# A change to a kernel

A Trainium2 kernel in raw Bass. Each change is traced through the code before it is run; then its result is given, and at the end why.

## The inputs

From the reference program:

~~~python
kernel_name = 'mk_conv_seq_d4_conv_nchw256_r4_f172ab'
~~~

The reference program's inputs, by name, type and shape:

~~~text
x: float32 [8, 64, 16, 16]
L0_conv_Wq: float32 [8, 64]
L0_conv_bq: float32 [8]
L0_conv_Wk: float32 [8, 64]
L0_conv_bk: float32 [8]
L0_conv_Wv: float32 [32, 64]
L0_conv_bv: float32 [32]
L0_conv_Wo: float32 [64, 32]
L0_conv_bo: float32 [64]
L0_conv_gamma: float32 [1]
L1_conv_Wq: float32 [8, 64]
L1_conv_bq: float32 [8]
L1_conv_Wk: float32 [8, 64]
L1_conv_bk: float32 [8]
L1_conv_Wv: float32 [64, 64]
L1_conv_bv: float32 [64]
L2_conv_gamma0: float32 [64]
L2_conv_beta0: float32 [64]
L2_conv_w0: float32 [64, 64, 3, 3]
L2_conv_gamma1: float32 [64]
L2_conv_beta1: float32 [64]
L2_conv_w1: float32 [64, 64, 3, 3]
L3_conv_weight: float32 [4, 4, 16]
L3_conv_bias: float32 [4, 16]
~~~

## The kernel

This version passes the check below. Parts that the changes do not touch are left out, as marked.

~~~python
from contextlib import ExitStack
import concourse.bass as bass
import numpy as np
from concourse import mybir
F32 = mybir.dt.float32
F16 = mybir.dt.float16
BF16 = mybir.dt.bfloat16
U32 = mybir.dt.uint32
ALU = mybir.AluOpType
ACT = mybir.ActivationFunctionType
AX = mybir.AxisListType
P = 128
B, C, H, W = 8, 64, 16, 16
G = 2
PAIRS = B // G
N = H * W
CH = N // P
FREE = PAIRS * N
LAYERS = 2
ITERS = LAYERS * PAIRS
CQ = C // 8
# ... lines 22 to 29 stand in the diff
Q = 4
CJ = C // Q
# ... lines 32 to 44 stand in the diff
K_FIRST = K_MH + 1
K_AVG = K_FIRST
K_DIF = K_AVG + P
K_REP = K_DIF + P
K_ONES = K_REP + P
K_MASKJ = K_ONES + P
K_MASKF = K_MASKJ + C
# ... lines 52 to 60 stand in the diff
    same_g = part[:, None] // C == part[None, :] // C
    k = np.zeros((P, K_COLS), np.float32)
    k[:, K_ID:K_ID + P] = np.eye(P)
# ... lines 64 to 67 left out
    k[:, K_MASKJ:K_MASKJ + C] = part[:, None] % CJ == part[None, :C] % CJ
    k[:, K_MASKF:K_MASKF + P] = same_g & (part[:, None] % CJ == part[None, :] % CJ)
    k[:, K_HOT:K_HOT + Q] = (part[:, None] % C) // CJ == np.arange(Q)
    k[:C, K_EPSN:K_EPSN + C] = BN_EPS * NTOT * np.eye(C)
# ... lines 72 to 79 stand in the diff
            return ctx.enter_context(nc.sbuf_tensor(name, shape, dt))
        def sem(name):
            return ctx.enter_context(nc.semaphore(name))
        xs = [sb(f"x{n}", [P, FREE]) for n in range(LAYERS + 1)]
# ... lines 84 to 110 stand in the diff
        var = [sb(f"var{n}", [P, 1]) for n in range(2)]
        rstd = [sb(f"rstd{n}", [P, 1]) for n in range(2)]
        bn_s = [sb(f"bn_s{n}", [P, 1]) for n in range(2)]
# ... lines 114 to 129 left out
        cov_q = sb("cov_q", [C, Q, Q + 1])
# ... lines 131 to 140 left out
        prod = sb("prod", [P, Q, Q])
        coef = sb("coef", [P, Q])
        placed = sb("placed", [P, G, Q, CJ])
# ... lines 144 to 153 stand in the diff
        pb_yt = banks[4:6]
# ... lines 155 to 178 stand in the diff
        sign_out, taps_out = sem("sign_out"), sem("taps_out")
        wabs_out, e_mm = sem("wabs_out"), sem("e_mm")
        bn_v = sem("bn_v")
        comb_mm = sem("comb_mm")
        var_out, rstd_out, bn_out = sem("var_out"), sem("rstd_out"), sem("bn_out")
        act_out, hi0_out, hi1_out, lo_out = sem("act_out"), sem("hi0_out"), sem("hi1_out"), sem("lo_out")
# ... lines 185 to 191 stand in the diff
        fw_out, fin_mm, stored = sem("fw_out"), sem("fin_mm"), sem("stored")
        bias_mm, bias_out = sem("bias_mm"), sem("bias_out")
        res_act, res_dve = sem("res_act"), sem("res_dve")
        ones_set, dmean_out, warm_set = sem("ones_set"), sem("dmean_out"), sem("warm_set")
        hot = kst[:, K_HOT:K_HOT + Q]
        block = ctx.enter_context(nc.Block())
        def x_of(i):
            lay, b = divmod(i, PAIRS)
            return xs[lay][:, b * N:(b + 1) * N]
# ... lines 201 to 205 left out
        def mixed(i):
            return pb_pv[:, 0:N] if i < ITERS - 1 else pb_v[:, 0:N]
        def lanes(g):
# ... lines 209 to 214 stand in the diff
            return ap.rearrange("p (r w) -> p r w", r=H)
        @block.sync
# ... lines 217 to 229 stand in the diff
            for k in range(PAIRS):
                sp.wait_ge((res_act, res_dve)[k % 2], k // 2 + 1)
                sp.dma_start(out[:, quarter(k)], res[:, quarter(k)]).then_inc(stored, 16)
            sp.wait_ge(stored, 16 * PAIRS)
# ... lines 234 to 258 stand in the diff
                pool.wait_ge(sign_out, n + 1)
                pool.wait_ge(pow2_out, n + 1)
                nc.gpsimd.tensor_scalar(taps[n][:], sign[n][:], bn_t[n][:, 2:3], 1.0,
                                        ALU.mult, ALU.mult).then_inc(taps_out, 1)
                pool.wait_ge(var_out, n + 1)
                nc.gpsimd.tensor_tensor(rstd[n][:], var[n][:], mh, ALU.pow).then_inc(rstd_out, 1)
            pool.wait_ge(piv_in, 1)
# ... lines 266 to 297 stand in the diff
                    act.wait_ge(total_out, 4 * i + 4)
                    nc.scalar.activation(lntot[:, i % 2, :], total[:, i % 2, :], ACT.Ln).then_inc(ln_out, 1)
            def exps(i):
                if i >= 2:
                    act.wait_ge(pv_mm, i - 1)
                for g in range(G):
                    act.wait_ge(t_mm, 2 * i + g + 1)
                    nc.scalar.activation(probs[:, i % 2, g], pb_t[g][:].rearrange("p (t n) -> p t n", t=CH),
                                         ACT.Exp).then_inc(exp_out, 1)
            def shift_rows(i):
# ... lines 308 to 327 stand in the diff
                    act.wait_ge(cw_in[n], 16)
                    nc.scalar.activation(sign[n][:], cw[n][:], ACT.Sign).then_inc(sign_out, 1)
            for n in range(2):
                if n == 1:
                    act.wait_ge(stats_out, 1)
                    nc.scalar.activation(z0[:], pb_conv[0][0][:, 0:N], ACT.Identity).then_inc(z0_out, 1)
                act.wait_ge(bn_out, n + 1)
                for q in range(PAIRS):
# ... lines 336 to 341 left out
                    if q == 0:
                        act.wait_ge(pads_set, 4)
                        rows = lanes(0)
                        nc.scalar.activation(padded(conv_in[n][0], rows, q), img(src[rows]), ACT.Relu,
                                             scale=bn_s[n][rows], bias=bn_b[n][rows]).then_inc(hi0_out, 1)
                    else:
                        nc.scalar.activation(act32[:, quarter(q)], src, ACT.Relu, scale=bn_s[n][:],
                                             bias=bn_b[n][:]).then_inc(act_out, 1)
                    rows = lanes(1)
# ... lines 351 to 355 left out
            for q in range(1, PAIRS):
                nc.scalar.activation(xc[:, quarter(q)], xs[LAYERS][:, quarter(q)], ACT.Identity,
                                     bias=npre[:]).then_inc(xc_out, 1)
            act.wait_ge(ones_set, 1)
            for q in range(PAIRS):
                act.wait_ge(yt_mm, q + 1)
                nc.scalar.activation(yt[:, 2 * q:2 * q + 2, :, 0:C],
                                     pb_yt[q % 2][:, 0:2 * P].rearrange("p (k g c) -> p k g c", k=2, g=G),
                                     ACT.Identity).then_inc(yt_out, 1)
            for j in range(Q - 1):
# ... lines 366 to 368 left out
                nc.scalar.activation(own[:, j + 1:j + 2], tt[:, j, j:j + 1], ACT.Identity, scale=hot[:, j:j + 1],
                                     bias=own[:, j:j + 1] if j else 0.0).then_inc(own_out, 1)
            act.wait_ge(bias_out, 1)
            for q in range(0, PAIRS, 2):
                act.wait_ge(fin_mm, q + 1)
                nc.scalar.activation(res[:, quarter(q)], pb_out[q][:, 0:N], ACT.Identity,
                                     bias=bias3[:]).then_inc(res_act, 1)
        @block.tensor
        def _(pe):
            mm = nc.tensor.matmul
            ident = kst[:, K_ID:K_ID + P]
            def value_weights():
                pe.wait_ge(vo0_in, 16)
                pe.wait_ge(prm_in, 16)
                mm(pb_e[:, 0:P], aw[0:C, A_V0:A_V0 + P], aw[0:C, A_O0:A_O0 + P], start=True, stop=True)
                mm(pb_e[:, P:P + 1], aw[0:C, A_O0:A_O0 + P], prm[0:C, P_BV0:P_BV0 + 1],
                   start=True, stop=True).then_inc(wv0_mm, 1)
            def keep_warm(count, bank=pb_warm):
                for _ in range(count):
# ... lines 388 to 406 stand in the diff
                for t in range(CH):
                    last = mm(pb_v[:, t * P:(t + 1) * P], x_of(i)[:, t * P:(t + 1) * P], wv,
# ... lines 409 to 454 stand in the diff
                    pe.wait_ge(rows_out, ITERS)
                for g in range(G):
                    pe.wait_ge(exp_out, 2 * i + g + 1)
                    for t in range(CH):
                        last = mm(mixed(i)[g * C:(g + 1) * C], vt[:, i % 2, t, g * C:(g + 1) * C],
                                  probs[:, i % 2, g, t, :], start=(t == 0), stop=(t == CH - 1))
                last.then_inc(pv_mm, 1)
            pe.wait_ge(warm_set, 1)
            keep_warm(WARM_START[0], pb_t[0])
# ... lines 464 to 496 stand in the diff
                   stop=True).then_inc(comb_mm, 1)
            def conv_taps(n, q, some):
                for k in some:
                    dy, dx = divmod(k, 3)
                    for g in range(G):
                        last = mm(img(pb_conv[n][q][lanes(g), 0:N]), taps[n][:, k, :],
                                  conv_in[n][g][:, q, dy:dy + H, dx:dx + W],
                                  start=(k == 0), stop=(k == TAPS - 1))
                if k == TAPS - 1:
                    last.then_inc(conv_mm, 1)
# ... lines 507 to 509 left out
            def transposed(q):
# ... lines 511 to 513 left out
                for k in range(2):
                    col = (2 * q + k) * P
                    last = nc.tensor.transpose(pb_yt[q % 2][:, k * P:(k + 1) * P], yc[:, col:col + P], ident)
                last.then_inc(yt_mm, 1)
            def gram(q):
                pe.wait_ge(yt_out, q + 1)
                for k in range(2 * q, 2 * q + 2):
                    for g in range(G):
                        last = mm(pb_gram[0:C, 0:C + 1], yt[:, k, g, 0:C], yt[:, k, g, :], start=False,
# ... lines 523 to 531 left out
            for n in range(2):
                last = mm(pb_mean[:, n:n + 1], kst[:, K_ONES:K_ONES + P], wabs[n][:],
# ... lines 534 to 548 left out
            mm(pb_small[:, 0:1], kst[:, K_AVG:K_AVG + P], mv[2][:, 0:1], start=True, stop=True).then_inc(comb_mm, 1)
# ... lines 550 to 561 left out
            gram(2)
            gram(3)
# ... lines 564 to 570 stand in the diff
            pe.wait_ge(dmean_out, 1)
            mix_w = final_w[:].rearrange("p g q j -> p (g q j)")
            mm(pb_bias[:, 1:2], mix_w, dmean[:], start=True, stop=True).then_inc(bias_mm, 1)
            for q in range(PAIRS):
                mm(pb_out[q][:, 0:N], mix_w, yc[:, quarter(q)], start=True, stop=True).then_inc(fin_mm, 1)
        @block.vector
        def _(dve):
            ve = nc.vector
            steps = [0]
            def step(ins):
                ins.then_inc(dve_step, 1)
                steps[0] += 1
                dve.wait_ge(dve_step, steps[0])
            ve.memset(warm[:].bitcast(U32), 0).then_inc(warm_set, 1)
            dve.wait_ge(prm_in, 16)
            def power_of_two(n):
                t, col = bn_t[n], (P_BNG0, P_BNG1)[n]
                step(ve.tensor_reduce(t[:, 0:1], prm[:, col:col + 2], AX.X, ALU.max, apply_absolute_value=True))
                step(ve.tensor_scalar(t[:, 1:2], t[:, 0:1], 1e-30, 1.0 / FP16_ROOM, ALU.max, ALU.mult))
                step(ve.tensor_scalar(t[:, 2:3].bitcast(U32), t[:, 1:2].bitcast(U32), 0x7F800000, None,
                                      ALU.bitwise_and))
                ve.reciprocal(t[:, 3:4], t[:, 2:3]).then_inc(pow2_out, 1)
                dve.wait_ge(pow2_out, n + 1)
                step(ve.tensor_scalar(t[:, 4:6], prm[:, col:col + 2], t[:, 3:4], None, ALU.mult))
            def layer_constant():
                dve.wait_ge(wv0_set, 1)
                ve.tensor_scalar(const0[:], pb_e[:, P:P + 1], prm[:, P_BO:P_BO + 1],
                                 prm[:, P_GAMMA:P_GAMMA + 1], ALU.add, ALU.mult).then_inc(const0_set, 1)
# ... lines 599 to 602 left out
            def maxima(i, g):
                if i >= 2:
                    dve.wait_ge(shift_out, i - 1)
                dve.wait_ge(s_mm, 2 * i + g + 1)
# ... lines 607 to 649 stand in the diff
                const = const0[:] if lay == 0 else prm[:, P_BV1:P_BV1 + 1]
                cols = slice(b * N, (b + 1) * N)
                ve.scalar_tensor_tensor(xs[lay + 1][:, cols], mixed(i), const, xs[lay][:, cols],
                                        ALU.add, ALU.add).then_inc(x_out, 1)
# ... lines 654 to 699 stand in the diff
            statistics(3)
            dve.wait_ge(kst_in, 16)
            def parts(n, q):
# ... lines 703 to 713 left out
                for g, hi_out in enumerate((hi0_out, hi1_out)):
                    dve.wait_ge(hi_out, n * PAIRS + q + 1)
                    ve.tensor_tensor(padded(conv_in[n][g], lanes(1 - g), q),
                                     img(act32[lanes(g), quarter(q)]), padded(conv_in[n][g], lanes(g), q),
                                     ALU.subtract).then_inc(lo_out, 1)
            for n in range(2):
# ... lines 720 to 744 left out
                dve.wait_ge(pads_set, 4)
# ... lines 746 to 755 left out
            ve.tensor_scalar(yc[:, first], yc[:, first], npre[:], None, ALU.add).then_inc(yc_out, 1)
            for q in range(1, PAIRS):
                dve.wait_ge(conv_mm, PAIRS + q + 1)
                dve.wait_ge(xc_out, q)
                ve.scalar_tensor_tensor(yc[:, quarter(q)], pb_conv[1][q][:, 0:N], emean[:, 1:2],
                                        xc[:, quarter(q)], ALU.mult, ALU.add).then_inc(yc_out, 1)
            dve.wait_ge(gram_mm, 1)
            step(ve.tensor_tensor(gmask[:].rearrange("p q j -> p (q j)"), pb_gram[0:C, 0:C],
                                  kst[0:C, K_MASKJ:K_MASKJ + C], ALU.mult))
            ve.tensor_copy(cov[:, Q:Q + 1], pb_gram[0:C, C:C + 1]).then_inc(cov_out, 1)
            step(ve.tensor_reduce(cov[:, 0:Q], gmask[:], AX.X, ALU.add))
            dve.wait_ge(cov_out, 1)
# ... lines 768 to 774 stand in the diff
            step(ve.tensor_tensor(dd[:], means[:].unsqueeze(2).to_broadcast([P, Q, Q]),
                                  means[:].unsqueeze(1).to_broadcast([P, Q, Q]), ALU.mult))
            step(ve.tensor_tensor(tt[:, :, 0:Q], rep[:, :, 0:Q], dd[:], ALU.subtract))
            for j in range(Q - 1):
                left, rows = Q - 1 - j, 2 * Q - 1 - j
                ve.reciprocal(inv[:, j:j + 1], tt[:, j, j:j + 1]).then_inc(inv_out, 1)
                dve.wait_ge(inv_out, j + 1)
                col = tt[:, j:j + 1, j + 1:].to_broadcast([P, left, rows])
# ... lines 783 to 789 left out
            ve.tensor_scalar(dpiv[:], tt[:, end, end:end + 1], hot[:, end:], own[:, end:end + 1],
                             ALU.mult, ALU.add).then_inc(piv_in, 1)
# ... lines 792 to 795 left out
            ve.tensor_scalar(dmean[:], pb_bias[:, 0:1], -2.0 / NTOT, None,
                             ALU.mult).then_inc(dmean_out, 1)
# ... lines 798 to 801 left out
            ve.tensor_scalar(final_w[:], placed[:], piv[:], None, ALU.mult).then_inc(fw_out, 1)
            dve.wait_ge(bias_mm, 1)
            ve.tensor_scalar(bias3[:], pb_bias[:, 1:2], prm[:, P_BIAS3:P_BIAS3 + 1], None,
                             ALU.add).then_inc(bias_out, 1)
            dve.wait_ge(bias_out, 1)
            for q in range(1, PAIRS, 2):
                dve.wait_ge(fin_mm, q + 1)
                ve.tensor_scalar(res[:, quarter(q)], pb_out[q][:, 0:N], bias3[:], None,
                                 ALU.add).then_inc(res_dve, 1)
def kernel(**inputs):
# ... lines 812 to 815 left out
        return np.concatenate([m, m], axis=0)
    def diagonal(m, rows=C):
        out = np.zeros((P, P), m.dtype)
        out[0:m.shape[0], 0:m.shape[1]] = m
# ... lines 820 to 845 stand in the diff
                      (P_BNB0, "L2_conv_beta0"), (P_BNG1, "L2_conv_gamma1"), (P_BNB1, "L2_conv_beta1")):
        params[:, col] = halves(a[name])
    params[:, P_BIAS3] = halves(a["L3_conv_bias"].reshape(C))
    w3 = a["L3_conv_weight"].transpose(2, 1, 0).reshape(CJ, Q * Q)
    params[:, P_W3:P_W3 + Q * Q] = np.concatenate([w3] * (G * Q), axis=0)
    conv_w = [halves(a[f"L2_conv_w{n}"].reshape(C, C, TAPS).transpose(1, 2, 0).reshape(C, TAPS * C))
# ... lines 852 to 865 stand in the diff
~~~

## The check

Each version is built for the chip and then run in the instruction-level simulator with its race detector on. The run must end, and the outputs must be finite and agree with the reference within bounds. A version can fail by a data race, a semaphore race, a deadlock, NaN or inf, wrong values, a read of memory that it has not written, or a refusal by the build. The simulator fills memory that was never written with NaN and refuses most reads of bytes that still belong to an earlier tile. The race detector takes semaphore waits and drains, with what follows from them, as order. Queue order serves between TensorE's matmuls and transposes, except in the row-tile case below; on another engine it does not order a compute instruction's write after an earlier compute instruction's read, whatever the distance. It also counts as data races, when nothing orders them, two engines on one PSUM bank and 32-partition quadrant, reads included; two matmuls from different row tiles of one tiling mode into one bank and quadrant; and two Pool instructions in which different Q7 cores both read or both write the same 16 partitions, the cores being counted from each operand's start partition. A wait on an engine's compute instruction covers its earlier compute instructions. Most reads of SBUF or PSUM bytes last written under another tensor's name are refused, padding included.

## Change 1, to the kernel above

~~~diff
--- before.py
+++ after.py
@@ -22,8 +22,9 @@
 CV = C // 2
 PARTS = ((0, 0), (0, 1), (1, 0), (1, 1), (0, 2), (2, 0), (1, 2), (2, 1))
 SPLIT = 3
-DEPTH = 4
-DVE_RESTS, DVE_PARTS = 1, 2
+BLOCK = 32
+PART_ROWS = (0, 64, 96)
+DVE_PAIRS = 1
 TAPS = 9
 WP = W + 2
 HALF = 512
@@ -32,13 +33,13 @@
 NTOT = B * N
 BN_EPS = 1e-5
 WARM = (4, 13, 2, 14, 3, 15)
-WARM_START = (6, 2, 3, 3)
-WARM_ATTENTION = (1, 2, 6, 2)
+WARM_START = (6, 2, 2, 3, 2, 2)
+WARM_ATTENTION = (1, 1, 4, 2)
 E_SQUARE_MIN = 1e-37
 FP16_ROOM = 128.0
-(P_BQ0, P_BK0, P_BQ1, P_BK1, P_GAMMA, P_BO, P_BV0, P_BV1, P_BNG0, P_BNB0, P_BNG1, P_BNB1,
- P_BIAS3, P_MQ1, P_MQ2, P_MK1, P_MK2) = range(17)
-P_W3 = 17
+(P_BQK0, P_BQK1, P_GAMMA, P_BO, P_BV0, P_BV1, P_BNG0, P_BNB0, P_BNG1, P_BNB1,
+ P_BIAS3) = range(11)
+P_W3 = 11
 P_COLS = P_W3 + Q * Q
 K_ID = 0
 K_MH = K_ID + P
@@ -52,9 +53,8 @@
 K_HOT = K_MASKF + P
 K_EPSN = K_HOT + Q
 K_COLS = K_EPSN + C + 1
-SHIFTS = SPLIT * G * CH
-A_Q0, A_K0, A_V0, A_O0, A_Q1, A_K1, A_V1 = (P * n for n in range(7))
-A_COLS = 7 * P
+A_P0, A_V0, A_O0, A_P1, A_V1 = (P * n for n in range(5))
+A_COLS = 5 * P
 def constants():
     part = np.arange(P)
     same_c = part[:, None] % C == part[None, :] % C
@@ -72,8 +72,15 @@
     k[:, K_MH] = -0.5
     return k
 def selectors():
-    rows = np.arange(SHIFTS)[:, None, None] % (G * CH)
-    return np.broadcast_to(rows == np.arange(G * CH)[None, :, None], (SHIFTS, G * CH, P)).astype(np.float32)
+    out = np.zeros((P, 3, P), np.float16)
+    out[:, 0] = np.eye(P)
+    for g in range(G):
+        for n, pair in enumerate(PARTS):
+            for o in range(2):
+                for ch in range(CQ):
+                    row = PART_ROWS[pair[o]] + (o * G + g) * CQ + ch
+                    out[row, 1 + o, g * C + n * CQ + ch] = 1.0
+    return out
 def build(nc, x, attn_w, params, consts, select, conv_w, out):
     with ExitStack() as ctx:
         def sb(name, shape, dt=F32):
@@ -84,27 +91,21 @@
         aw = sb("aw", [P, A_COLS])
         prm = sb("prm", [P, P_COLS])
         kst = sb("kst", [P, K_COLS])
-        sel = sb("sel", [SHIFTS, G * CH, P])
+        half = sb("half", [P, 3, P], F16)
         cw = [sb(f"cw{n}", [P, TAPS, C]) for n in range(2)]
         wv0 = sb("wv0", [P, P])
         const0 = sb("const0", [P, 1])
-        proj = sb("proj", [P, 2, 2, N])
-        cut1 = sb("cut1", [P, 2, N], BF16)
-        rest = sb("rest", [P, 2, N])
-        cut2 = sb("cut2", [P, 2, N], BF16)
-        qk = sb("qk", [P, DEPTH, 2, N], BF16)
+        parts16 = sb("parts16", [P, ITERS, N], BF16)
+        rest = sb("rest", [P, ITERS, N])
+        qk = sb("qk", [P, ITERS, 2, N], BF16)
         vt = sb("vt", [P, 2, CH, P])
         negmax = sb("negmax", [P, 2, G * CH])
-        junk = sb("junk", [P, G * CH, N], BF16)
         total = sb("total", [P, 2, G * CH])
         lntot = sb("lntot", [P, 2, G * CH])
-        shift = sb("shift", [P, G * CH])
-        shift_r = sb("shift_r", [P, G * CH])
-        shift_p = sb("shift_p", [P, 2, SPLIT, G * CH], BF16)
-        shift_t = sb("shift_t", [SHIFTS, 2, P], BF16)
-        sel16 = sb("sel16", [SHIFTS, G * CH, P], BF16)
+        shift = sb("shift", [P, 2, CH, P])
+        shift_t = sb("shift_t", [P, 2, N], BF16)
+        ones16 = sb("ones16", [P, P], BF16)
         probs = sb("probs", [P, 2, G, CH, N])
-        ident16 = sb("ident16", [P, P], BF16)
         stats = [sb(f"stats{n}", [P, 6 * k]) for n, k in ((0, PAIRS), (1, PAIRS), (2, 1))]
         mv = [sb(f"mv{n}", [P, 2]) for n in range(3)]
         npre = sb("npre", [P, 1])
@@ -144,10 +145,9 @@
         final_w = sb("final_w", [P, G, Q, CJ])
         res = sb("res", [P, FREE])
         banks = [ctx.enter_context(nc.psum_tensor(f"bank{n}", [P, HALF], F32)) for n in range(8)]
-        pb_q, pb_v, pb_pv = banks[0], banks[1], banks[3]
-        pb_proj = (pb_q[:, 0:N], pb_pv[:, N:2 * N])
+        pb_rep, pb_v, pb_pv = banks[0], banks[1], banks[3]
+        pb_rows = pb_v[:, N:2 * N]
         pb_s, pb_t = [banks[n] for n in (2, 4, 5)], banks[6:8]
-        pb_shift = pb_v[:].bitcast(BF16)[:, 4 * P:5 * P]
         pb_conv = [[banks[n] for n in ns] for ns in ((0, 1, 4, 5), (6, 7, 2, 0))]
         pb_small = banks[3]
         pb_e = banks[5]
@@ -155,24 +155,26 @@
         pb_gram = banks[1]
         pb_out = pb_conv[1]
         pb_warm = banks[6]
+        pb_q = banks[0]
         pb_mean = banks[7]
         R_COL = 8
         pb_bias = banks[4]
         x_in = [sem(f"x_in{n}") for n in range(PAIRS)]
-        qk0_in, vo0_in, aw1_in = sem("qk0_in"), sem("vo0_in"), sem("aw1_in")
-        prm_in, id_in, sel_in, kst_in = sem("prm_in"), sem("id_in"), sem("sel_in"), sem("kst_in")
+        p0_in, vo0_in, aw1_in = sem("p0_in"), sem("vo0_in"), sem("aw1_in")
+        prm_in, id_in, half_in, kst_in = sem("prm_in"), sem("id_in"), sem("half_in"), sem("kst_in")
         cw_in = [sem(f"cw_in{n}") for n in range(2)]
         pads_set = sem("pads_set")
         wv0_mm, wv0_set, const0_set = sem("wv0_mm"), sem("wv0_set"), sem("const0_set")
-        qk_mm, qk_out = sem("qk_mm"), sem("qk_out")
+        proj_mm, part0_out, rest_out = sem("proj_mm"), sem("part0_out"), sem("rest_out")
+        part1_out, part2_out = sem("part1_out"), sem("part2_out")
+        rep_mm, qk_out = sem("rep_mm"), sem("qk_out")
         v_mm, v_out = sem("v_mm"), sem("v_out")
         s_mm, max_out = sem("s_mm"), sem("max_out")
-        cut2_out, parts_out = sem("cut2_out"), sem("parts_out")
         total_out, ln_out, shift_out = sem("total_out"), sem("ln_out"), sem("shift_out")
+        shift0_out, shift1_out = sem("shift0_out"), sem("shift1_out")
         rows_mm, rows_out = sem("rows_mm"), sem("rows_out")
-        id16_set, sel_set = sem("id16_set"), sem("sel_set")
+        shift_set, ones16_set = sem("shift_set"), sem("ones16_set")
         pow2_out = sem("pow2_out")
-        cut_out, rest_out = sem("cut_out"), sem("rest_out")
         t_mm, exp_out = sem("t_mm"), sem("exp_out")
         pv_mm, x_out = sem("pv_mm"), sem("x_out")
         dve_step, w3_set = sem("dve_step"), sem("w3_set")
@@ -185,7 +187,7 @@
         conv_mm, stats_out, z0_out = sem("conv_mm"), sem("stats_out"), sem("z0_out")
         yc_out, pre_out, xc_out = sem("yc_out"), sem("pre_out"), sem("xc_out")
         yt_mm, yt_out = sem("yt_mm"), sem("yt_out")
-        gram_mm, cov_out, rep_mm = sem("gram_mm"), sem("cov_out"), sem("rep_mm")
+        gram_mm, cov_out, cov_mm = sem("gram_mm"), sem("cov_out"), sem("cov_mm")
         sum_mm, own_out = sem("sum_mm"), sem("own_out")
         inv_out = sem("inv_out")
         piv_in, piv_out = sem("piv_in"), sem("piv_out")
@@ -209,6 +211,15 @@
             return slice(g * C, (g + 1) * C)
         def quarter(q):
             return slice(q * N, (q + 1) * N)
+        def proj(i):
+            return (banks[7] if i in (1, 3) else pb_pv)[:, N:2 * N]
+        def bias_of(i):
+            return P_BQK0 if i < PAIRS else P_BQK1
+        def shifts_of(i, part):
+            return shift[:, i % 2].rearrange("p u (g c) -> p g u c", g=G)[:, :, :, part]
+        def shift_tops(i, part):
+            view = shift[:, i % 2].bitcast(BF16)
+            return view.rearrange("p u (g c) -> p g u c", g=G)[:, :, :, 2 * part + 1]
         def padded(t, rows, q):
             return t[rows, q, 1:H + 1, 1:W + 1]
         def img(ap):
@@ -217,13 +228,13 @@
         def _(sp):
             sp.dma_start(xs[0][:, quarter(0)], x[:, quarter(0)]).then_inc(x_in[0], 16)
             sp.dma_start(prm[:], params).then_inc(prm_in, 16)
-            sp.dma_start(aw[:, A_V0:A_Q1], attn_w[:, A_V0:A_Q1]).then_inc(vo0_in, 16)
             sp.dma_start(xs[0][:, quarter(1)], x[:, quarter(1)]).then_inc(x_in[1], 16)
-            sp.dma_start(kst[:, 0:K_FIRST], consts[:, 0:K_FIRST]).then_inc(id_in, 16)
-            sp.dma_start(sel[:], select).then_inc(sel_in, 16)
+            sp.dma_start(half[:], select).then_inc(half_in, 16)
+            sp.dma_start(aw[:, A_V0:A_P1], attn_w[:, A_V0:A_P1]).then_inc(vo0_in, 16)
             for b in range(2, PAIRS):
                 sp.dma_start(xs[0][:, quarter(b)], x[:, quarter(b)]).then_inc(x_in[b], 16)
-            sp.dma_start(aw[:, A_Q1:], attn_w[:, A_Q1:]).then_inc(aw1_in, 16)
+            sp.dma_start(aw[:, A_P1:], attn_w[:, A_P1:]).then_inc(aw1_in, 16)
+            sp.dma_start(kst[:, 0:K_FIRST], consts[:, 0:K_FIRST]).then_inc(id_in, 16)
             for n in range(2):
                 sp.dma_start(cw[n][:], conv_w[n].rearrange("p (t c) -> p t c", t=TAPS)).then_inc(cw_in[n], 16)
             sp.dma_start(kst[:, K_FIRST:], consts[:, K_FIRST:]).then_inc(kst_in, 16)
@@ -234,25 +245,42 @@
         @block.gpsimd
         def _(pool):
             zeroed = [t[:].rearrange("p b r w -> p (b r w)").bitcast(U32) for t in conv_in[0] + conv_in[1]]
+            nc.gpsimd.memset(shift[:], 0.0).then_inc(shift_set, 1)
+            nc.gpsimd.memset(ones16[:], 1.0).then_inc(ones16_set, 1)
             nc.gpsimd.memset(yt[:, :, :, C:C + 1], 1.0).then_inc(ones_set, 1)
-            def own_parts(i):
-                if i >= DEPTH:
-                    pool.wait_ge(t_mm, 2 * (i - DEPTH + 1))
-                for o in range(2):
-                    pool.wait_ge(cut2_out, 2 * i + o + 1)
-                    nc.gpsimd.tensor_tensor(qk[:, i % DEPTH, o], rest[:, o], cut2[:, o],
-                                            ALU.subtract).then_inc(parts_out, 1)
-            for i in range(ITERS):
-                if i > DVE_PARTS:
-                    own_parts(i - 1)
-                for o in range(2 if i >= DVE_RESTS else 0):
-                    pool.wait_ge(cut_out, 2 * i + o + 1)
-                    pool.wait_ge(parts_out, 2 * (i - 1) + o + 1)
-                    nc.gpsimd.tensor_tensor(rest[:, o], proj[:, i % 2, o], cut1[:, o],
-                                            ALU.subtract).then_inc(rest_out, 1)
-                if i < len(zeroed):
-                    nc.gpsimd.memset(zeroed[i], 0).then_inc(pads_set, 1)
-            own_parts(ITERS - 1)
+            nc.gpsimd.memset(zeroed[0], 0).then_inc(pads_set, 1)
+            def later_parts(i):
+                pool.wait_ge(rest_out, i + 1)
+                nc.gpsimd.tensor_copy(parts16[C:P, i], rest[C:P, i]).then_inc(part1_out, 1)
+                pool.wait_ge(part1_out, i + 1)
+                last = slice(PART_ROWS[2], P)
+                nc.gpsimd.tensor_tensor(parts16[last, i], rest[last, i], parts16[last, i],
+                                        ALU.subtract).then_inc(part2_out, 1)
+            def shifts(i):
+                pool.wait_ge(ln_out, i + 1)
+                if i == 0:
+                    pool.wait_ge(shift_set, 1)
+                if i >= 2:
+                    pool.wait_ge(rows_mm, i - 1)
+                nc.gpsimd.tensor_tensor(shifts_of(i, 0), negmax[:, i % 2].rearrange("p (g u) -> p g u", g=G),
+                                        lntot[:, i % 2].rearrange("p (g u) -> p g u", g=G),
+                                        ALU.subtract).then_inc(shift0_out, 1)
+                pool.wait_ge(shift0_out, i + 1)
+                nc.gpsimd.tensor_tensor(shifts_of(i, 1), shifts_of(i, 0), shift_tops(i, 0),
+                                        ALU.subtract).then_inc(shift1_out, 1)
+                pool.wait_ge(shift1_out, i + 1)
+                nc.gpsimd.tensor_tensor(shifts_of(i, 2), shifts_of(i, 1), shift_tops(i, 1),
+                                        ALU.subtract).then_inc(shift_out, 1)
+            for i in range(DVE_PAIRS, PAIRS - 1):
+                later_parts(i)
+            shifts(0)
+            later_parts(PAIRS - 1)
+            for i in range(ITERS - 1):
+                if PAIRS <= i + 3 < ITERS:
+                    later_parts(i + 3)
+                shifts(i + 1)
+                if i + 1 < len(zeroed):
+                    nc.gpsimd.memset(zeroed[i + 1], 0).then_inc(pads_set, 1)
             pool.wait_ge(id_in, 16)
             mh = kst[:, K_MH:K_MH + 1]
             for n in range(2):
@@ -266,32 +294,21 @@
             nc.gpsimd.tensor_tensor(piv[:], dpiv[:], mh, ALU.pow).then_inc(piv_out, 1)
         @block.scalar
         def _(act):
-            act.dma_start(aw[:, A_Q0:A_V0], attn_w[:, A_Q0:A_V0]).then_inc(qk0_in, 16)
+            act.dma_start(aw[:, A_P0:A_V0], attn_w[:, A_P0:A_V0]).then_inc(p0_in, 16)
             nc.scalar.preload_act_table_set("natural_log_exp_and_others")
             act.wait_ge(prm_in, 16)
             def value_weights():
                 act.wait_ge(wv0_mm, 1)
                 nc.scalar.activation(wv0[:], pb_e[:, 0:P], ACT.Identity,
                                      scale=prm[:, P_GAMMA:P_GAMMA + 1]).then_inc(wv0_set, 1)
-            def copies16():
-                act.wait_ge(id_in, 16)
-                nc.scalar.activation(ident16[:], kst[:, K_ID:K_ID + P], ACT.Identity).then_inc(id16_set, 1)
-                act.wait_ge(sel_in, 16)
-                nc.scalar.activation(sel16[:], sel[:], ACT.Identity).then_inc(sel_set, 1)
-            def project_out(i):
-                for o, bias in enumerate((P_BQ0, P_BK0) if i < PAIRS else (P_BQ1, P_BK1)):
-                    act.wait_ge(qk_mm, 2 * i + o + 1)
-                    if i >= 2:
-                        act.wait_ge(rest_out, 2 * (i - 2) + o + 1)
-                    nc.scalar.activation(proj[:, i % 2, o, :], pb_proj[o], ACT.Identity,
-                                         bias=prm[:, bias:bias + 1]).then_inc(qk_out, 1)
             def totals(i, g):
                 if i >= 2:
                     act.wait_ge(shift_out, i - 1)
                 act.wait_ge(max_out, 2 * i + g + 1)
                 for t in range(CH):
                     n = g * CH + t
-                    nc.scalar.activation(junk[:, n, :], pb_s[(2 * i + g) % 3][:, t * N:(t + 1) * N], ACT.Exp,
+                    part = pb_s[(2 * i + g) % 3][:, t * N:(t + 1) * N]
+                    nc.scalar.activation(part, part, ACT.Exp,
                                          bias=negmax[:, i % 2, n:n + 1],
                                          accum_out=total[:, i % 2, n:n + 1]).then_inc(total_out, 1)
                 if g == 1:
@@ -308,20 +325,15 @@
                 act.wait_ge(rows_mm, i + 1)
                 if i >= 2:
                     act.wait_ge(t_mm, 2 * (i - 1))
-                nc.scalar.activation(shift_t[:, i % 2, :], pb_shift[0:SHIFTS],
-                                     ACT.Identity).then_inc(rows_out, 1)
-            for i in range(-3, ITERS):
-                if 0 <= i + 1 < ITERS:
+                nc.scalar.activation(shift_t[:, i % 2, :], pb_rows, ACT.Identity).then_inc(rows_out, 1)
+            value_weights()
+            for i in range(-1, ITERS):
+                if i + 1 < ITERS:
                     totals(i + 1, 0)
                     totals(i + 1, 1)
-                if i + 3 < ITERS:
-                    project_out(i + 3)
-                if i == -3:
-                    value_weights()
-                    copies16()
                 if i >= 0:
                     exps(i)
-                if 0 <= i + 1 < ITERS:
+                if i + 1 < ITERS:
                     shift_rows(i + 1)
                 if i in (ITERS - 2, ITERS - 1):
                     n = i - (ITERS - 2)
@@ -388,19 +400,27 @@
                     mm(bank[:], warm[:, 0:P], warm[:], start=True, stop=True)
             def project(i):
                 wait_x(pe, i)
-                if i >= 1:
-                    pe.wait_ge(qk_out, 2 * i)
                 if i in (0, PAIRS):
-                    pe.wait_ge(qk0_in if i == 0 else aw1_in, 16)
-                for o, w in enumerate((A_Q0, A_K0) if i < PAIRS else (A_Q1, A_K1)):
-                    mm(pb_proj[o], aw[:, w:w + P], x_of(i), start=True, stop=True).then_inc(qk_mm, 1)
+                    pe.wait_ge(p0_in if i == 0 else aw1_in, 16)
+                if i >= 2:
+                    pe.wait_ge(rest_out, i - 1 if i < PAIRS else i)
+                w = A_P0 if i < PAIRS else A_P1
+                mm(proj(i), aw[:, w:w + P], x_of(i), start=True, stop=True).then_inc(proj_mm, 1)
+            def replicate(i):
+                pe.wait_ge(part2_out, i + 1)
+                if i == 0:
+                    pe.wait_ge(half_in, 16)
+                else:
+                    pe.wait_ge(qk_out, i)
+                for o in range(2):
+                    last = mm(pb_rep[:, o * N:(o + 1) * N], half[:, 1 + o, :], parts16[:, i], start=True, stop=True)
+                last.then_inc(rep_mm, 1)
             def values(i):
                 if i >= PAIRS:
                     wait_x(pe, i)
                 if i >= 1:
                     pe.wait_ge(v_out, i)
-                if i >= 2:
-                    pe.wait_ge(rows_out, i - 1)
+                    pe.wait_ge(rows_out, i)
                 if i == 0:
                     pe.wait_ge(wv0_set, 1)
                 wv = wv0[:] if i < PAIRS else aw[:, A_V1:A_V1 + P]
@@ -409,46 +429,48 @@
                               start=True, stop=True)
                 last.then_inc(v_mm, 1)
             def scores(i):
-                pe.wait_ge(parts_out, 2 * i + 2)
+                pe.wait_ge(qk_out, i + 1)
                 for g in range(G):
                     unit = 2 * i + g
                     if unit >= 3:
                         pe.wait_ge(total_out, CH * (unit - 2))
                     if unit == 2:
                         pe.wait_ge(const0_set, 1)
+                for t in range(CH):
+                    for g in range(G):
+                        rows = slice(C * g, C * (g + 1))
+                        last = mm(pb_s[(2 * i + g) % 3][:, t * N:(t + 1) * N], qk[rows, i, 0, t * P:(t + 1) * P],
+                                  qk[rows, i, 1, :], start=True, stop=True)
+                        if t == CH - 1:
+                            last.then_inc(s_mm, 1)
+            def scores_t(i):
+                if i == 0:
+                    pe.wait_ge(rest_out, PAIRS)
+                    pe.wait_ge(ones16_set, 1)
+                else:
+                    pe.wait_ge(exp_out, 2 * i)
+                for t in range(CH):
+                    for g in range(G):
+                        rows = slice(C * g, C * (g + 1))
+                        mm(pb_t[g][:, t * N:(t + 1) * N], qk[rows, i, 1, t * P:(t + 1) * P],
+                           qk[rows, i, 0, :], start=(t == 0), stop=False, skip_group_check=True)
+                pe.wait_ge(rows_out, i + 1)
+                for g in range(G):
                     rows = slice(C * g, C * (g + 1))
-                    for t in range(CH):
-                        last = mm(pb_s[unit % 3][:, t * N:(t + 1) * N], qk[rows, i % DEPTH, 0, t * P:(t + 1) * P],
-                                  qk[rows, i % DEPTH, 1, :], start=True, stop=True)
-                    last.then_inc(s_mm, 1)
-            def scores_t(i):
-                pe.wait_ge(rows_out, i + 1)
-                if i == 0:
-                    pe.wait_ge(sel_set, 1)
-                for g in range(G):
-                    if i >= 1:
-                        pe.wait_ge(exp_out, 2 * i - 1 + g)
-                    rows = slice(C * g, C * (g + 1))
-                    for t in range(CH):
-                        mm(pb_t[g][:, t * N:(t + 1) * N], qk[rows, i % DEPTH, 1, t * P:(t + 1) * P],
-                           qk[rows, i % DEPTH, 0, :], start=True, stop=True, skip_group_check=True)
-                        for u in range(CH):
-                            col = t * N + u * P
-                            last = mm(pb_t[g][:, col:col + P], sel16[:, g * CH + u, :], shift_t[:, i % 2, :],
-                                      start=False, stop=True, skip_group_check=True)
-                    last.then_inc(t_mm, 1)
+                    mm(pb_t[g][:].rearrange("p (t n) -> p t n", t=CH), ones16[rows, :],
+                       shift_t[rows, i % 2, :].unsqueeze(1).to_broadcast([C, CH, N]),
+                       start=False, stop=True, skip_group_check=True).then_inc(t_mm, 1)
             def shifts_to_rows(i):
                 pe.wait_ge(shift_out, i + 1)
                 pe.wait_ge(v_out, i + 1)
-                if i == 0:
-                    pe.wait_ge(id16_set, 1)
-                nc.tensor.transpose(pb_shift[0:SHIFTS],
-                                    shift_p[:, i % 2].rearrange("p s n -> p (s n)"),
-                                    ident16[:]).then_inc(rows_mm, 1)
+                tops = shift[:, i % 2].bitcast(BF16)
+                for u in range(CH):
+                    last = mm(pb_rows[:, u * P:(u + 1) * P], tops[:, u, 1::2], half[:, 0, :], start=True, stop=True)
+                last.then_inc(rows_mm, 1)
             def mix(i):
                 pe.wait_ge(v_out, i + 1)
                 if i < ITERS - 1:
-                    pe.wait_ge(qk_out, 2 * min(i + 4, ITERS))
+                    pe.wait_ge(rest_out, min(max(i + 4, PAIRS), ITERS))
                     if i >= 1:
                         pe.wait_ge(x_out, i)
                 else:
@@ -464,33 +486,36 @@
             project(0)
             value_weights()
             keep_warm(WARM_START[1], pb_t[0])
-            for i in range(2):
-                project(i + 1)
-                scores(i)
-                values(i)
-                if i == 1:
-                    shifts_to_rows(0)
-                keep_warm(WARM_START[i + 2], pb_t[0])
-            for i in range(ITERS - 2):
+            project(1)
+            replicate(0)
+            keep_warm(WARM_START[2], pb_t[0])
+            scores(0)
+            values(0)
+            project(2)
+            replicate(1)
+            keep_warm(WARM_START[3], pb_t[0])
+            scores(1)
+            project(3)
+            keep_warm(WARM_START[4], pb_t[0])
+            shifts_to_rows(0)
+            replicate(2)
+            keep_warm(WARM_START[5], pb_t[0])
+            values(1)
+            for i in range(ITERS):
                 scores_t(i)
+                if PAIRS <= i + 3 < ITERS:
+                    project(i + 3)
+                if i + 2 < ITERS:
+                    scores(i + 2)
+                else:
+                    keep_warm(WARM_ATTENTION[i + 2 - ITERS], pb_rep)
+                if i + 1 < ITERS:
+                    shifts_to_rows(i + 1)
+                mix(i)
+                if i + 2 < ITERS:
+                    values(i + 2)
                 if i + 3 < ITERS:
-                    project(i + 3)
-                else:
-                    pe.wait_ge(qk_out, 2 * ITERS)
-                    keep_warm(WARM_ATTENTION[0], pb_q)
-                values(i + 2)
-                scores(i + 2)
-                shifts_to_rows(i + 1)
-                if i + 3 == ITERS:
-                    keep_warm(WARM_ATTENTION[1], pb_q)
-                mix(i)
-            scores_t(ITERS - 2)
-            keep_warm(WARM_ATTENTION[2], pb_q)
-            shifts_to_rows(ITERS - 1)
-            keep_warm(WARM_ATTENTION[3], pb_q)
-            scores_t(ITERS - 1)
-            mix(ITERS - 2)
-            mix(ITERS - 1)
+                    replicate(i + 3)
             def combine(n):
                 mm(pb_small[:, 0:2], kst[:, K_AVG:K_AVG + P], mv[n][:], start=True, stop=True)
                 mm(pb_small[:, 2:3], kst[:, K_DIF:K_DIF + P], mv[n][:, 0:1], start=True,
@@ -564,7 +589,7 @@
             keep_warm(WARM[4])
             pe.wait_ge(cov_out, 2)
             mm(pb_small[:, R_COL:R_COL + Q * (Q + 1)], kst[0:C, K_REP:K_REP + P],
-               cov_q[:].rearrange("p i r -> p (i r)"), start=True, stop=True).then_inc(rep_mm, 1)
+               cov_q[:].rearrange("p i r -> p (i r)"), start=True, stop=True).then_inc(cov_mm, 1)
             mm(pb_bias[:, 0:1], kst[0:C, K_AVG:K_AVG + P], cov[:, Q:Q + 1], start=True, stop=True).then_inc(sum_mm, 1)
             keep_warm(WARM[5])
             pe.wait_ge(fw_out, 1)
@@ -607,43 +632,29 @@
                 ve.tensor_reduce(negmax[:, i % 2, g * CH:(g + 1) * CH],
                                  pb_s[(2 * i + g) % 3][:].rearrange("p (t n) -> p t n", t=CH),
                                  AX.X, ALU.max, negate=True).then_inc(max_out, 1)
-            def cut_first(i, o):
-                m = (P_MQ1, P_MK1)[o]
-                if i >= 1:
-                    dve.wait_ge(rest_out, 2 * (i - 1) + o + 1)
-                dve.wait_ge(qk_out, 2 * i + o + 1)
-                ve.tensor_scalar(cut1[:, o], proj[:, i % 2, o], prm[:, m:m + 1], None,
-                                 ALU.mult).then_inc(cut_out, 1)
-                if i < DVE_RESTS:
-                    dve.wait_ge(cut_out, 2 * i + o + 1)
-                    ve.tensor_tensor(rest[:, o], proj[:, i % 2, o], cut1[:, o], ALU.subtract).then_inc(rest_out, 1)
-            def cut_second(i, o):
-                m = (P_MQ2, P_MK2)[o]
-                dve.wait_ge(rest_out, 2 * i + o + 1)
-                if i >= 1:
-                    dve.wait_ge(parts_out, 2 * (i - 1) + o + 1)
-                ve.tensor_scalar(cut2[:, o], rest[:, o], prm[:, m:m + 1], None, ALU.mult).then_inc(cut2_out, 1)
-            def own_parts(i):
-                dve.wait_ge(cut2_out, 2 * i + 2)
-                ve.tensor_tensor(qk[:, i % DEPTH], rest[:], cut2[:], ALU.subtract).then_inc(parts_out, 2)
+            def first_parts(i):
+                dve.wait_ge(proj_mm, i + 1)
+                bias = bias_of(i)
+                ve.tensor_scalar(parts16[:, i], proj(i), prm[:, bias:bias + 1], None, ALU.add).then_inc(part0_out, 1)
+                dve.wait_ge(part0_out, i + 1)
+                ve.scalar_tensor_tensor(rest[C:P, i], proj(i)[C:P], prm[C:P, bias:bias + 1], parts16[C:P, i],
+                                        ALU.add, ALU.subtract).then_inc(rest_out, 1)
+            def later_parts(i):
+                dve.wait_ge(rest_out, i + 1)
+                ve.tensor_copy(parts16[C:P, i], rest[C:P, i]).then_inc(part1_out, 1)
+                dve.wait_ge(part1_out, i + 1)
+                last = slice(PART_ROWS[2], P)
+                ve.tensor_tensor(parts16[last, i], rest[last, i], parts16[last, i],
+                                 ALU.subtract).then_inc(part2_out, 1)
+            def queries_keys(i):
+                dve.wait_ge(rep_mm, i + 1)
+                ve.tensor_copy(qk[:, i].rearrange("p o n -> p (o n)"), pb_rep[:]).then_inc(qk_out, 1)
             def values_out(i):
                 dve.wait_ge(v_mm, i + 1)
-                if i >= 1:
-                    dve.wait_ge(rows_out, i)
                 if i >= 2:
                     dve.wait_ge(pv_mm, i - 1)
                 ve.tensor_copy(vt[:, i % 2],
                                pb_v[:, 0:CH * P].rearrange("p (t c) -> p t c", t=CH)).then_inc(v_out, 1)
-            def shifts(i):
-                dve.wait_ge(ln_out, i + 1)
-                if i >= 2:
-                    dve.wait_ge(rows_mm, i - 1)
-                p = shift_p[:, i % 2]
-                ve.tensor_tensor(shift[:], negmax[:, i % 2, :], lntot[:, i % 2, :], ALU.subtract)
-                step(ve.tensor_tensor(p[:, 0, :], negmax[:, i % 2, :], lntot[:, i % 2, :], ALU.subtract))
-                ve.tensor_tensor(shift_r[:], shift[:], p[:, 0, :], ALU.subtract)
-                step(ve.tensor_tensor(p[:, 1, :], shift[:], p[:, 0, :], ALU.subtract))
-                ve.tensor_tensor(p[:, 2, :], shift_r[:], p[:, 1, :], ALU.subtract).then_inc(shift_out, 1)
             def add_shortcut(i):
                 lay, b = divmod(i, PAIRS)
                 dve.wait_ge(pv_mm, i + 1)
@@ -654,46 +665,37 @@
             def statistics(b):
                 dve.wait_ge(x_out, ITERS - PAIRS + b + 1)
                 step(ve.bn_stats(stats[0][:, 6 * b:6 * b + 6], xs[LAYERS][:, b * N:(b + 1) * N]))
-            for o in range(2):
-                cut_first(0, o)
-            for o in range(2):
-                cut_second(0, o)
+            first_parts(0)
+            later_parts(0)
+            first_parts(1)
+            queries_keys(0)
             layer_constant()
-            own_parts(0)
-            for o in range(2):
-                cut_first(1, o)
             maxima(0, 0)
             maxima(0, 1)
-            for o in range(2):
-                cut_second(1, o)
+            first_parts(2)
+            queries_keys(1)
             values_out(0)
-            own_parts(1)
-            shifts(0)
-            cut_first(2, 0)
+            first_parts(3)
             maxima(1, 0)
-            cut_first(2, 1)
-            for i in range(ITERS - 2):
-                maxima(i + 1, 1)
-                cut_second(i + 2, 0)
+            maxima(1, 1)
+            queries_keys(2)
+            for i in range(ITERS):
                 if i >= 1:
                     add_shortcut(i - 1)
-                cut_second(i + 2, 1)
-                values_out(i + 1)
-                shifts(i + 1)
-                if i + 3 < ITERS:
-                    cut_first(i + 3, 0)
-                    cut_first(i + 3, 1)
-                maxima(i + 2, 0)
-            maxima(ITERS - 1, 1)
-            add_shortcut(ITERS - 3)
-            values_out(ITERS - 1)
-            statistics(0)
-            shifts(ITERS - 1)
-            statistics(1)
-            for n in range(2):
-                power_of_two(n)
-            add_shortcut(ITERS - 2)
-            statistics(2)
+                if i >= 1 and i + 2 < ITERS:
+                    queries_keys(i + 2)
+                if i + 1 < ITERS:
+                    values_out(i + 1)
+                if PAIRS <= i + 3 < ITERS:
+                    first_parts(i + 3)
+                if i + 2 < ITERS:
+                    maxima(i + 2, 0)
+                    maxima(i + 2, 1)
+                if i >= PAIRS + 1:
+                    statistics(i - PAIRS - 1)
+                if i == ITERS - 2:
+                    for n in range(2):
+                        power_of_two(n)
             ve.tensor_copy(tt[:, :, Q:2 * Q],
                            prm[:, P_W3:P_W3 + Q * Q].rearrange("p (i r) -> p i r", i=Q)).then_inc(w3_set, 1)
             add_shortcut(ITERS - 1)
@@ -768,7 +770,7 @@
             ve.tensor_tensor(cov_q[:], cov[:].unsqueeze(1).to_broadcast([C, Q, Q + 1]),
                              kst[0:C, K_HOT:K_HOT + Q].unsqueeze(2).to_broadcast([C, Q, Q + 1]),
                              ALU.mult).then_inc(cov_out, 1)
-            dve.wait_ge(rep_mm, 1)
+            dve.wait_ge(cov_mm, 1)
             dve.wait_ge(w3_set, 1)
             rep = pb_small[:, R_COL:R_COL + Q * (Q + 1)].rearrange("p (i r) -> p i r", i=Q)
             step(ve.tensor_copy(means[:], rep[:, :, Q]))
@@ -820,26 +822,23 @@
         out[rows:rows + m.shape[0], C:C + m.shape[1]] = m
         return out
     x = a["x"].reshape(G, PAIRS, C, N).transpose(0, 2, 1, 3).reshape(P, FREE)
-    def groups(m):
-        out = np.zeros(m.shape[:-1] + (C,), m.dtype)
-        for n in range(len(PARTS)):
-            out[..., n * CQ:(n + 1) * CQ] = m
-        return out
+    def projection(wq, wk):
+        out = np.zeros((P, P // BLOCK, 2, G, CQ), wq.dtype)
+        for g in range(G):
+            rows = slice(g * C, (g + 1) * C)
+            out[rows, :, 0, g] = wq.T[:, None, :]
+            out[rows, :, 1, g] = wk.T[:, None, :]
+        return out.reshape(P, P)
     attn_w = np.concatenate([
-        diagonal(groups(a["L0_conv_Wq"].T)), diagonal(groups(a["L0_conv_Wk"].T)),
+        projection(a["L0_conv_Wq"], a["L0_conv_Wk"]),
         diagonal(a["L0_conv_Wv"], CV), diagonal(a["L0_conv_Wo"].T, CV),
-        diagonal(groups(a["L1_conv_Wq"].T)), diagonal(groups(a["L1_conv_Wk"].T)),
+        projection(a["L1_conv_Wq"], a["L1_conv_Wk"]),
         diagonal(a["L1_conv_Wv"].T)], axis=1)
     params = np.zeros((P, P_COLS), np.float32)
+    for lay, col in enumerate((P_BQK0, P_BQK1)):
+        both = np.concatenate([a[f"L{lay}_conv_b{o}"] for o in "qqkk"])
+        params[:, col] = np.concatenate([both] * (P // BLOCK))
     for g in range(G):
-        row = g * C
-        for lay, (pq, pk) in enumerate(((P_BQ0, P_BK0), (P_BQ1, P_BK1))):
-            params[row:row + C, pq] = groups(a[f"L{lay}_conv_bq"])
-            params[row:row + C, pk] = groups(a[f"L{lay}_conv_bk"])
-        for n, (part_q, part_k) in enumerate(PARTS):
-            at = slice(row + n * CQ, row + (n + 1) * CQ)
-            params[at, P_MQ1], params[at, P_MQ2] = part_q >= 1, part_q == 2
-            params[at, P_MK1], params[at, P_MK2] = part_k >= 1, part_k == 2
         params[g * CV:(g + 1) * CV, P_BV0] = a["L0_conv_bv"]
     params[:, P_GAMMA] = a["L0_conv_gamma"][0]
     for col, name in ((P_BO, "L0_conv_bo"), (P_BV1, "L1_conv_bv"), (P_BNG0, "L2_conv_gamma0"),
@@ -852,14 +851,14 @@
               for n in range(2)]
     nc = bacc.Bacc("TRN2", target_bir_lowering=False, num_devices=1)
     arrays = {"x_in": x, "attn_w": attn_w, "params": params, "consts": constants(),
-              "select": selectors().reshape(SHIFTS, G * CH * P),
+              "select": selectors().reshape(P, 3 * P),
               "conv_w0": conv_w[0], "conv_w1": conv_w[1]}
     arrays = {name: np.ascontiguousarray(v) for name, v in arrays.items()}
     t = {name: nc.dram_tensor(name, v.shape, mybir.dt.from_np(v.dtype), kind="ExternalInput").ap()
          for name, v in arrays.items()}
     out = nc.dram_tensor("out", (P, FREE), F32, kind="ExternalOutput").ap()
     build(nc, t["x_in"], t["attn_w"], t["params"], t["consts"],
-          t["select"].rearrange("p (n m) -> p n m", n=G * CH), [t["conv_w0"], t["conv_w1"]], out)
+          t["select"].rearrange("p (n m) -> p n m", n=3), [t["conv_w0"], t["conv_w1"]], out)
     r = run_bass_kernel_spmd(nc, [arrays], core_ids=[0])
     got = r.results[0]["out"]
     return got.reshape(G, C, PAIRS, N).transpose(0, 2, 1, 3).reshape(B, C, H, W)
~~~

### Trace

1. Hunks in order.
- Constants: `BLOCK`, `PART_ROWS`, `DVE_PAIRS=1`; parameter and weight columns renumbered; `SHIFTS` removed.
- `selectors()`: fp16 [128,3,128], an identity and two gather matrices.
- SBUF: new `half` (F16), `parts16`, `rest`, `qk` with 8 slots, `shift` [P,2,2,128], `shift_t` [P,2,256], `ones16`; `junk`, `sel16`, `ident16` removed.
- PSUM: `pb_rep`=bank0, `pb_rows`=bank1[256:512], `proj(i)`=bank7 upper half for i=1,3, else bank3 upper half.
- Semaphores added; the old `rep_mm` becomes `cov_mm`.
- SP: DMA order changed.
- Pool: memsets, `later_parts`, `shifts`.
- ACT: in-place Exp in `totals`; `project_out` and `copies16` removed.
- PE: `project`, `replicate`, `scores`, `scores_t`, `shifts_to_rows`, `mix`, new schedule.
- DVE: `first_parts`, `later_parts`, `queries_keys`; `values_out` loses its `rows_out` wait; new schedule.
- Host: `projection`, biases.

2. Orders (ITERS=8, PAIRS=4, CH=2).
- PE: warm, P0, VW, warm, P1, R0, S0, V0, P2, R1, S1, P3, SR0, R2, V1. Loop i: ST(i), P(i+3) for i=1..4, S(i+2) or warm, SR(i+1), M(i), V(i+2), R(i+3).
- DVE: fp0, lp0, fp1, qk0, const, max0, fp2, qk1, vo0, fp3, max1, qk2. Loop i: add(i-1), qk(i+2), vo(i+1), fp(i+3), max(i+2).
- Pool: lp1, lp2, sh0, lp3, sh1, then lp4, sh2, lp5, sh3, up to lp7, sh5, sh6, sh7.
- ACT: VW, tot0, rows0; then tot(i+1), exps(i), rows(i+1).

3. Deadlock? The prologue runs as follows.
- R1 needs lp1, which needs only fp1.
- S1 needs qk1, const and tot(0,0). P3 needs `rest_out>=2`.
- SR0 needs sh0 and vo0; sh0 follows lp2, which needs fp2 and so P2, already issued.
- V1 needs rows0, directly after tot0 on ACT.
- ST0 needs `rest_out>=4`, from fp3 after P3.
- Trip 1: P4 needs x4, from add(0), which needs M0 in trip 0. S3 needs qk3, from R3 at the end of trip 0. SR2 needs sh2, behind lp4, fp4 and P4, all earlier, and vo2 from V2.
- M1 needs `rest_out>=5` (fp4). M4 to M6 need 8, and fp7 falls in trip 4.
No cycle forms.

4. Two producers on `part1_out` and `part2_out`? DVE gives increment 1. Pool lp1 waits `rest_out>=2`, raised by fp1. Before fp1, DVE waited `part1_out>=1`, and fp1 follows the `part2_out` instruction on the same queue; a wait on a compute instruction covers its engine's earlier compute instructions. Each count has one source.

5. Pool cores in `later_parts`. The copy has input and output both from partition 64. After `wait_ge(part1_out, i+1)` the subtract has all operands from partition 96. Counted from the start partition, cores 0-3 write 64..127 in the copy and cores 0-1 write 96..127 in the subtract.
- Within one i, the `part1_out` wait orders them.
- Across i: lp1's subtract is followed by lp2's `wait_ge(rest_out, 3)` and copy. That count comes from fp2, behind P2, which follows V0 and waits `rest_out>=1`. R1, which waits `part2_out>=2`, comes after P2 on PE. No chain leads from lp1's subtract to lp2's copy.
- In the subtract core 0 reads and writes partitions 96..111; in the next copy core 2 does. The bytes differ (slot 1 against slot 2).

6. Does that pair count? The rule names two Pool instructions in which different cores both read or both write the same 16 partitions, and gives no condition on bytes. The Trainium skill (GPSIMD Engine Reference) states that consecutive Pool instructions are no barrier between cores.
- The same pattern occurs earlier: `memset(zeroed[0], 0)` writes from partition 0, so core 4 writes 64..79. The lp1 copy writes `parts16[C:P]` with core 0 on 64..79.
- lp1 waits only `rest_out>=2`. That chain is fp1, P1, warm-up and DMAs; no `pads_set`, `shift_set` or `ones16_set` wait lies in it (`wait_x` is left out).
- The removed Pool code used full 128-partition operands, so this mismatch is new.
By the rule as stated, these pairs are unordered on every schedule.

7. Bank 7. P1 writes the upper half, fp1 reads it, P3 waits `rest_out>=2`, and ST0 waits `rest_out>=4` before writing `pb_t[1]`. The prologue warm-ups use bank 6. Ordered.

8. Bank 3. P2 waits `rest_out>=1`; M0 waits 4. P4 waits 4 and x via `wait_x(4)`, whose body is left out; add(0) produces that quarter. fp4 reads while M1 is held by `rest_out>=5`. add(1) precedes fp5 on the same engine. No printed line leaves a gap.

9. Bank 1.
- V(i) waits `v_out>=i` and `rows_out>=i`; SR(i) waits `v_out>=i+1`.
- vo(i) against ACT rows(i-1): V(i) already waited `rows_out>=i`, so the dropped wait is covered through `v_mm`.
- rows(i) follows SR(i), which follows vo(i).
- M7 waits `rows_out>=8` and `v_out>=8`.

10. Bank 0. R(i) waits `qk_out>=i`. The warm-ups at i=6,7 follow S7, which waited `qk_out>=8`.

11. Score banks and row tiles.
- S(i): g=0,1 use different banks. Units 2,3 use banks 5,2; unit 3 waits `total_out>=2`, the in-place Exps of unit 0, which followed max0.
- Bank 2 was written by rows 0..63 in unit 0 and by rows 64..127 in unit 3; that wait orders them.
- The two in-place Exps touch disjoint halves on one engine.
- VW's ACT read of bank 5 precedes V0; `const0_set` covers DVE, and DVE waits `wv0_set`.

12. Values.
- ST: `start=(t==0)` clears the bank's bits, t=1 overwrites clear columns, and the ones matmul accumulates. The Trainium skill (PSUM — Partial Sum Buffer) allows this for disjoint columns.
- `shift` is zeroed; columns g·64+0..2 hold three parts; `tops[:, u, 1::2]` are the high halves. The ones matmul sums 64 rows, 61 of them zero.
- Parts: rows 0..127 hold part 0 until 64..127 are overwritten with part 1, and 96..127 then get part 2. The selector rows `PART_ROWS + (o*G+g)*8+ch` match the `projection` layout and "qqkk".
- fp16 against bf16 in one matmul: the Trainium skill does not say whether this is allowed.

13. `shift` reuse. sh(i) waits `rows_mm>=i-1`, and sh0 waits `shift_set`. `negmax` and `total` reuse waits `shift_out>=i-1`. Closed.

14. Weighing. PSUM ordering, counts and values hold. A refusal of the mixed-dtype matmul would come first but has no support in the printed lines. The Pool pairs of steps 5 and 6 fit the stated rule; the remaining doubt is whether the detector also requires overlapping bytes. The forecast is a data race on the Pool queue at the first `later_parts` copy.

Verdict before the run: it fails with a data race (chance of passing: 42 in 100).

### Result

The version failed with a data race.

~~~text
RaceCondition: Serialization hazard (Pool instruction with Q7 core 4 writing SBUF partitions 64-79 then Pool instruction with Q7 core 0 writing SBUF partitions 64-79): the earlier instruction is Pool instruction #8 and engine Pool is only synchronized with Pool instructions through #4 when the current instruction issues; two Q7 cores both reading, or both writing, the same 16 SBUF partitions at the same time can corrupt data and hang the Pool engine (seen on trn2 hardware). Make the Pool engine wait for the earlier instruction's completion before it issues the current one.
Earlier instruction:
I-78 :  PL Memset out=[dt.uint32@conv_in00_set:[[648, 128], [1, 648]]] mode=Const constant=0  update:S[pads_set]++1
Current instruction:
I-80 :  PL TensorCopy wait:S[rest_out]>=2 out=[dt.bfloat16@parts16_set+131328:[[2048, 64], [1, 256]]] in=[dt.float32@rest_set+131328:[[2048, 64], [1, 256]]]  update:S[part1_out]++1
~~~

## Trying a fix

Step 6 found this pair: #8 is `memset(zeroed[0], 0)`, core 4 on partitions 64-79; the lp1 copy starts at 64 with core 0 there, Pool being covered only through #4. Every start-partition switch, also into `shifts`, needs Pool's own completion wait.

~~~diff
--- before.py
+++ after.py
@@ -252,4 +252,8 @@
             def later_parts(i):
                 pool.wait_ge(rest_out, i + 1)
+                pool.wait_ge(part2_out, i)
+                pool.wait_ge(pads_set, min(max(i - 2, 1), len(zeroed)))
+                if i >= PAIRS - 1:
+                    pool.wait_ge(shift_out, i - 2)
                 nc.gpsimd.tensor_copy(parts16[C:P, i], rest[C:P, i]).then_inc(part1_out, 1)
                 pool.wait_ge(part1_out, i + 1)
@@ -259,4 +263,5 @@
             def shifts(i):
                 pool.wait_ge(ln_out, i + 1)
+                pool.wait_ge(part2_out, min(i + 3, ITERS))
                 if i == 0:
                     pool.wait_ge(shift_set, 1)
~~~

Before each copy from partition 64, Pool now waits for its last memset, subtract or shift; before each `shifts`, for the last subtract. All counts come from earlier Pool instructions, plus the one DVE `part2_out` that is ordered first, so no cycle should form. The open risks are a fault that the early stop hid, such as the mixed fp16 and bf16 matmuls or the left-out `wait_x`; these weigh less than the closed pairs. Chance of passing: 83 in 100.

The patched version passed the check.

The run confirms that the waits close the Pool pairs, though each was not tested alone and the patched version was not run on a chip. The patch cures the fault. It gives up the overlap of Pool cores at those switches and nothing of the change. Some waits add no order: `part2_out` at 8 in `shifts(6)` and `shifts(7)` repeats the one in `shifts(5)`. The try says that every switch of start partition needs Pool's own completion wait, which is too wide: a chain of waits through other engines serves as well. The step from `shifts(4)` to the copy of `later_parts(7)` has one, if the left-out `wait_x` waits for `x_out` as step 8 assumes: the transfer of the shifts to rows waits for `shift_out` at 5 and precedes `mix(3)` on the TensorE queue, and `add_shortcut(3)`, `project(7)` and `first_parts(7)` follow from that. The printed Pool lines show no further place to mend.

## Why change 1 failed

The deciding rule comes from the check and the message: different cores that both write the same 16 partitions need a wait or an explicit drain between them, even when the two tensors differ. Before the change, no wait ordered the Pool instruction right after each of these memsets behind it either. They were protected because the neighbouring Pool operands all began at partition 0, so each core kept its own partitions. The message reports that such pairs can corrupt data and hang the Pool engine, as seen on trn2 hardware.

The trace in hindsight. Step 6 decided it, and its reading of the rule holds.

The result settles step 14's doubt: overlapping bytes are not required. The fp16-by-bf16 matmul of step 12 is accepted by the build and stands in the patched version.

Step 5's pair, subtract against next copy, is closed there by `pool.wait_ge(part2_out, i)`. The trace missed the unordered pairs between `later_parts` and `shifts`, such as the subtract of `later_parts(2)` against `shifts(0)`, and those between the later memsets and the copy that follows each. Steps 3, 6 and 8 rested partly on the left-out `wait_x`.

To carry over. When a change gives a Pool instruction an operand that starts at a partition other than 0, count the cores from that start for it and its Pool neighbours, memsets included. Check for a completion wait, direct or through a chain over other engines, or an explicit drain, wherever different cores both read or both write the same 16 partitions, even in different tensors.
